# A change to a kernel

A Trainium2 kernel in raw Bass. Each change is traced through the code before it is run; then its result is given, and at the end why.

## The inputs

From the reference program:

~~~python
kernel_name = 'mk_decoder_preln_d4_seqx_r8_82c281'
~~~

The reference program's inputs, by name, type and shape:

~~~text
x: float32 [16, 128, 128]
ctx_1024: float32 [16, 77, 128]
itok_BxS2_0_2047: int32 [16, 77]
mask_SxS2_ff0: float32 [128, 77]
mask_BxS2_bf0: bool [16, 77]
L0_attn_ln1_g: float32 [128]
L0_attn_ln1_b: float32 [128]
L0_attn_ln2_g: float32 [128]
L0_attn_ln2_b: float32 [128]
L0_attn_W1: float32 [128, 512]
L0_attn_b1: float32 [512]
L0_attn_W2: float32 [512, 128]
L0_attn_b2: float32 [128]
L0_xattn_Wq: float32 [128, 128]
L0_xattn_bq: float32 [128]
L0_xattn_Wk: float32 [128, 128]
L0_xattn_bk: float32 [128]
L0_xattn_Wv: float32 [128, 128]
L0_xattn_bv: float32 [128]
L0_xattn_Wout: float32 [128, 128]
L0_xattn_bout: float32 [128]
L0_ffn_router_w: float32 [128, 8]
L0_ffn_router_b: float32 [8]
L0_ffn_w1: float32 [8, 128, 1024]
L0_ffn_b1: float32 [8, 1024]
L0_ffn_w2: float32 [8, 512, 128]
L0_ffn_b2: float32 [8, 128]
L1_attn_Wq: float32 [128, 128]
L1_attn_bq: float32 [128]
L1_attn_Wk: float32 [128, 128]
L1_attn_bk: float32 [128]
L1_attn_Wv: float32 [128, 128]
L1_attn_bv: float32 [128]
L1_attn_Wo: float32 [128, 128]
L1_attn_bo: float32 [128]
L1_xattn_Wq: float32 [128, 128]
L1_xattn_bq: float32 [128]
L1_xattn_Wk: float32 [128, 128]
L1_xattn_bk: float32 [128]
L1_xattn_Wv: float32 [128, 128]
L1_xattn_bv: float32 [128]
L1_xattn_Wo: float32 [128, 128]
L1_xattn_bo: float32 [128]
L1_ffn_qweights: int32 [6, 128, 128]
L1_ffn_scales: float32 [6, 128, 8]
L1_ffn_biases: float32 [6, 128]
L1_ffn_lora_a: float32 [6, 32, 128]
L1_ffn_lora_b: float32 [6, 128, 32]
L1_ffn_ln_gamma: float32 [3, 128]
L1_ffn_ln_beta: float32 [3, 128]
L2_attn_Wq: float32 [128, 128]
L2_attn_bq: float32 [128]
L2_attn_Wk: float32 [128, 128]
L2_attn_bk: float32 [128]
L2_attn_Wv: float32 [128, 128]
L2_attn_bv: float32 [128]
L2_attn_Wo: float32 [128, 128]
L2_attn_bo: float32 [128]
L2_attn_sample_idx: int32 [35]
L2_xattn_ln_gamma: float32 [128]
L2_xattn_ln_beta: float32 [128]
L2_xattn_w_q: float32 [128, 1024]
L2_xattn_w_kv: float32 [128, 2048]
L2_xattn_w_out: float32 [1024, 128]
L2_xattn_b_out: float32 [128]
L2_xattn_gate: float32 [1]
L2_ffn_U1: float32 [128, 32]
L2_ffn_V1: float32 [32, 512]
L2_ffn_b1: float32 [512]
L2_ffn_U2: float32 [512, 32]
L2_ffn_V2: float32 [32, 128]
L2_ffn_b2: float32 [128]
L3_attn_w_qkv: float32 [384, 128]
L3_attn_w_out: float32 [128, 128]
L3_xattn_Wk: float32 [128, 128]
L3_xattn_Wv: float32 [128, 128]
L3_xattn_bv: float32 [128]
L3_xattn_Wq: float32 [128, 128]
L3_xattn_bq: float32 [128]
L3_xattn_Wo: float32 [128, 128]
L3_xattn_bo: float32 [128]
L3_ffn_wg: float32 [8, 128]
L3_ffn_w1: float32 [8, 256, 128]
L3_ffn_w3: float32 [8, 256, 128]
L3_ffn_w2: float32 [8, 128, 256]
~~~

## The kernel

This version passes the check below. Parts that the changes do not touch are left out, as marked.

~~~python
from contextlib import ExitStack
import numpy as np
import concourse.bass as bass
from concourse import mybir
F32 = mybir.dt.float32
BF16 = mybir.dt.bfloat16
I32 = mybir.dt.int32
U8 = mybir.dt.uint8
ALU = mybir.AluOpType
ACT = mybir.ActivationFunctionType
AX = mybir.AxisListType
NB, S, D = 16, 128, 128
SC = 77
H, DH = 16, 8
U = 4
UA = 2
GA = UA * S
NG = NB // U
GT = U * S
WINDOW = 32
# ... lines 21 to 23 left out
NSAMP = 35
# ... lines 25 to 42 left out
WAT, WSPAN, _at = {}, {}, 0
for _block, _parts in WIDTHS:
    if _block == "L3_ffn":
        WHBM, WCOLS = _at + sum(n for _, n in _parts), _at
# ... lines 47 to 51 left out
    WSPAN[_block] = (_first, _at)
assert WSPAN["L3_ffn"][1] <= WSPAN["L0_ffn"][1]
COLS = [("L0a_g1", 1), ("L0a_b1", 1), ("L0a_fb", 4), ("L0x_bq", 1), ("L0x_bk", 1), ("L0x_bv", 1),
# ... lines 55 to 63 left out
    at, out = 0, {}
# ... lines 65 to 68 left out
CAT, NCOLS = offsets(COLS)
RAT, NROWS = offsets(ROWS)
KAT, NCONST = offsets(CONSTS)
NORM = dict(xg_ready=1, stats=U, moments=U, vareps=1, rstd=1, xn_ready=U, xnT_psum=1, xnT_ready=1)
HEADS = dict(xg_ready=1, stats=UA, moments=UA, vareps=1, rstd=1, xn_ready=UA, xnT_psum=1, xnT_ready=1,
             k_ready=4, v_ready=1, s_psum=8, s_max=8, s_sub=8, p_ready=8, pt_psum=8, pt_ready=8, o_psum=8,
             o_recip=UA, o_ready=UA, x_done=1)
QKV = dict(q_psum=1, q_ready=1, k_psum=1, v_psum=1, oT_psum=1, oT_ready=1, y_psum=1)
# ... lines 77 to 79 left out
def merged(*parts):
    out = {}
    for p in parts:
        for k, v in p.items():
            out[k] = out.get(k, 0) + v
    return out
LN = dict(stats=U, moments=U, vareps=1, rstd=1, xn_ready=U)
LNT = dict(xnT_psum=1, xnT_ready=1)
# ... lines 88 to 98 stand in the diff
                                      m_step=3, mT_psum=1, top=9, sel_psum=1, sel_ready=2, x_done=1)),
    "L2_attn": merged(HEADS, QKV, dict(vm_psum=1, vm_ready=1, o_mix=2 * UA)),
    "L2_xattn": merged(NORM, LN, dict(ctx_ready=1, q_psum=8, q_ready=8, k_psum=8, k_ready=8, v_psum=8,
                                           v_ready=8, s_psum=16, s_max=16, s_sub=16, p_ready=16, s_sum=16,
                                           s_rec=16, s_nrm=16, pt_psum=16, pt_ready=16, o_psum=16,
                                           oT_ready=16, y_psum=1, x_done=1)),
    "L2_ffn": merged(NORM, dict(q_psum=1, q_ready=1, f_psum=4, f_ready=4, o_psum=1, oT_ready=1, y_psum=1,
                                x_done=1)),
    "L3_attn": merged(NORM, PROJ, dict(q_psum=1, q_ready=1, k_psum=2, v_ready=2, elu_min=3, elu_exp=3, k_ready=2,
                                       s_psum=U, kv_ready=2 * U, o_psum=U, o_recip=2 * U, o_ready=U)),
    "L3_xattn": merged(NORM, PROJ, dict(ctx_ready=1, q_psum=1, q_ready=1, k_psum=1, k_ready=1, v_psum=1,
                                        v_ready=1, s_psum=1, s_max=1, s_sub=1, p_ready=1, s_sum=1, s_rec=1,
# ... lines 111 to 116 left out
NAMES = sorted({k for d in PER.values() for k in d})
BASE, _sum = {}, {n: 0 for n in NAMES}
_sum["x_done"] = 4
for _b in BLOCKS:
    BASE[_b] = dict(_sum)
    for _k, _v in PER[_b].items():
        _sum[_k] += GROUPS[_b] * _v
def build(nc, io):
    with ExitStack() as ctx:
        def sb(name, shape, dt=F32):
            return ctx.enter_context(nc.sbuf_tensor(name, shape, dt))
        def psum(name, shape, dt=F32):
# ... lines 129 to 134 stand in the diff
        setup_g = ctx.enter_context(nc.semaphore("setup_g"))
        setup_a = ctx.enter_context(nc.semaphore("setup_a"))
        lora_psum = ctx.enter_context(nc.semaphore("lora_psum"))
        passed_v = ctx.enter_context(nc.semaphore("passed_v"))
        passed_t = ctx.enter_context(nc.semaphore("passed_t"))
        stored = ctx.enter_context(nc.semaphore("stored"))
# ... lines 141 to 148 left out
        w_all = sb("w_all", [128, WCOLS])
        consts = sb("consts", [128, NCONST])
        cols = sb("cols", [128, NCOLS])
        rows = sb("rows", [1, NROWS])
        x = sb("x", [128, NB * D])
        ctxT = sb("ctxT", [128, NB * SC])
        ones = sb("ones", [128, 128])
        mean_w = sb("mean_w", [128, 128])
        neghalf = sb("neghalf", [128, U])
        window_bf = sb("window_bf", [128, S], BF16)
# ... lines 159 to 165 stand in the diff
        pad_u8 = pad_words[:, :].bitcast(U8)
        cmask = sb("cmask", [128, NB * SC])
        idx_i = sb("idx_i", [128, NSAMP], I32)
        idx_f = sb("idx_f", [128, 2, NSAMP])
        onehot = sb("onehot", [128, NSAMP])
        wt = sb("wt", [128, 768])
# ... lines 172 to 181 left out
        kTr = sb("kTr", [128, GT])
        kTx = sb("kTx", [128, U, 4, S])
        vx = sb("vx", [128, U, H, DH + 1])
# ... lines 185 to 192 stand in the diff
        on = sb("on", [128, GT])
        oT = sb("oT", [128, GT])
        on2, oT2 = on[:, 0:GA], oT[:, 0:GA]
        ctxg = sb("ctxg", [128, U * SC])
        ctxa = ctxg[:, :].rearrange("p (a k) -> p a k", a=2)
        xna, xnTa, qTa = [t[:, :].rearrange("p (a k) -> p a k", a=2) for t in (xn, xnT, qT)]
# ... lines 199 to 204 stand in the diff
        rm = sb("rm", [128, 6, U])
        xsT = sb("xsT", [128, U * NSAMP])
# ... lines 207 to 217 left out
        hold = w_all[:, WAT["L2x_wkv"][0]:WAT["L2x_wkv"][0] + NB * D]
        assert 8 * GT + 8 * U * SC <= 7168 and a0 + 7168 + U * 1024 <= WSPAN["L0_ffn"][1]
        ps = psum("ps", [128, 8, 512])
        psS = [ps[:, 0:2, :], ps[:, 2:4, :]]
        psT = ps[:, 4:6, :]
        psA, psB = ps[:, 6, :], ps[:, 7, :]
        bankS, bankT, bankM = [ps[:, 0, :], ps[:, 1, :]], [ps[:, 2, :], ps[:, 3, :]], [ps[:, 6, :], ps[:, 7, :]]
        bankO = [ps[:, 4, :], ps[:, 5, :]]
        def w(name, a=0, b=None):
            at, n = WAT[name]
            return w_all[:, at + a:at + (n if b is None else b)]
        def col(name, i=0):
            return cols[:, CAT[name][0] + i:CAT[name][0] + i + 1]
# ... lines 231 to 233 left out
        def const(name):
            at, n = KAT[name]
            return consts[:, at:at + n]
        ident, bdiag, bdiag16 = const("ident"), const("bdiag"), const("bdiag16")
        heads4, rank, part = const("heads4"), const("rank"), const("part")
        ones_row = ones[0:1, 0:128]
# ... lines 240 to 253 stand in the diff
            sp.dma_start(g2b[:, 1, :], io["ln2_b"].partition_broadcast(128)).then_inc(small_in, 16)
            sp.dma_start(gate[:, 0:1], io["gate"].partition_broadcast(128)).then_inc(small_in, 16)
# ... lines 256 to 263 stand in the diff
            a, z = WSPAN["L2_xattn"]
            sp.dma_start(w_all[:, a:z], io["w"][:, a:z]).then_inc(loaded["L2_xattn"], 16)
            sp.wait_ge(sem["x_done"], BASE["L2_ffn"]["x_done"])
            a, z = WSPAN["L3_ffn"]
            sp.dma_start(w_all[:, a:z], io["w"][:, WCOLS:WHBM]).then_inc(loaded["L3_ffn"], 16)
            sp.wait_ge(sem["x_done"], _sum["x_done"])
            sp.dma_start(io["out"], x[:, :]).then_inc(stored, 16)
            sp.wait_ge(stored, 16)
        def norm_dve(dve, at, r, src, dst, after=None):
# ... lines 273 to 285 left out
                                        ALU.subtract, ALU.mult).then_inc(sem["xn_ready"], 1)
# ... lines 287 to 308 left out
            nc.scalar.copy(dst[:, :], psA[:, :]).then_inc(sem["xnT_ready"], 1)
# ... lines 310 to 339 left out
        def turn_pe(pe, c, at, t):
            pe.wait_ge(*at("p_ready", t + 1))
            if at.has(t - 1):
                pe.wait_ge(*at("pt_ready", t - 1))
            for j in range(4):
# ... lines 345 to 359 stand in the diff
                                       vx[0:c.nk, UA * par + u, h, :], start=True, stop=True)
            ins.then_inc(sem["o_psum"], 1)
        def flip_next_pe(pe, c, nxt, o):
            for u in range(UA):
# ... lines 364 to 376 stand in the diff
            else:
                keys = xt
# ... lines 379 to 391 stand in the diff
            ins.then_inc(sem["v_psum"], 1)
        def mean_next_pe(pe, c, nxt, o):
            pe.wait_ge(*nxt("v_ready", 1))
            pe.wait_ge(*nxt("q_ready", 1))
            for u in range(UA):
                ins = nc.tensor.matmul(bankM[0][:, u * 128:(u + 1) * 128], mean_w[:, :],
                                       vx[:, UA * o + u, :, 0:DH], start=True, stop=True)
# ... lines 399 to 404 stand in the diff
        def out_pe(pe, c, prev):
            pe.wait_ge(*prev("oT_ready", 1))
            for u in range(UA):
                dst = bankO[1][:, u * S:(u + 1) * S]
                nc.tensor.matmul(dst, oT2[:, u * S:(u + 1) * S], w(c.pre + "_wo"), start=True, stop=False)
                ins = nc.tensor.matmul(dst, ones_row, row(c.pre + "_bo"), start=False, stop=True)
# ... lines 411 to 470 stand in the diff
            mx = smx[:, t % 2, 0:4]
            dve.wait_ge(*cur("s_psum", t + 1))
            if c.mask:
                m = cmask[:, bass.ts(cur.g * UA + u, SC)].unsqueeze(1).broadcast_to([128, 4, SC])
                nc.vector.tensor_tensor(sv, sv, m, ALU.add).then_inc(sem["s_mask"], 1)
                dve.wait_ge(*cur("s_mask", t + 1))
            nc.vector.tensor_reduce(mx, sv, AX.X, ALU.max).then_inc(sem["s_max"], 1)
            dve.wait_ge(*cur("s_max", t + 1))
            if cur.has(t - 3):
                dve.wait_ge(*cur("pt_psum", t - 3))
            nc.vector.tensor_tensor(p4[:, t % 4, 0:4 * c.nk].rearrange("p (j k) -> p j k", j=4), sv,
                                    mx.unsqueeze(2).broadcast_to([128, 4, c.nk]),
                                    ALU.subtract).then_inc(sem["s_sub"], 1)
        def finish_dve(dve, c, at, u):
            dve.wait_ge(*at("o_psum", 4 * u + 4))
            ov = bankO[u][:, 0:H * (DH + 1)].rearrange("p (h e) -> p h e", h=H)
            nc.vector.reciprocal(rec[:, u, :], ov[:, :, DH]).then_inc(sem["o_recip"], 1)
            dve.wait_ge(*at("o_recip", u + 1))
            dv = on2[:, u * S:(u + 1) * S]
            dh = dv.rearrange("p (h e) -> p h e", h=H)
            rb = rec[:, u, :].unsqueeze(2).broadcast_to([128, H, DH])
            if c.kind == "top":
                nc.vector.tensor_tensor(rec[:, u, :], rec[:, u, :], sel_all[:, 0, bass.ts(at.g * UA + u, H)],
                                        ALU.mult).then_inc(sem["o_mix"], 1)
                dve.wait_ge(*at("o_mix", 2 * u + 1))
                nc.vector.tensor_tensor(dh, ov[:, :, 0:DH], rb, ALU.mult).then_inc(sem["o_mix"], 1)
                dve.wait_ge(*at("o_mix", 2 * u + 2))
                nc.vector.tensor_tensor(dv, dv, vmean[at.par][:, u * S:(u + 1) * S],
                                        ALU.add).then_inc(sem["o_ready"], 1)
            else:
                nc.vector.tensor_tensor(dh, ov[:, :, 0:DH], rb, ALU.mult).then_inc(sem["o_ready"], 1)
        def load_next_dve(dve, c, nxt, cur):
# ... lines 503 to 507 left out
            nc.vector.tensor_copy(xg[:, 0:GA], x[:, bass.ts(nxt.g, GA)]).then_inc(sem["xg_ready"], 1)
# ... lines 509 to 511 left out
            dve.wait_ge(*nxt("stats", UA))
# ... lines 513 to 515 left out
            dve.wait_ge(*nxt("moments", UA))
            nc.vector.tensor_scalar(ve[:, 0:UA], mv[:, 0:UA, 1], EPS, None, ALU.add).then_inc(sem["vareps"], 1)
        def norm_next_dve(dve, c, nxt, o):
            dve.wait_ge(*nxt("rstd", 1))
# ... lines 520 to 564 stand in the diff
                                    bankM[0][:, 0:GA].rearrange("p (n e) -> p n e", e=DH),
                                    sel_all[:, 1, bass.ts(nxt.g, UA * H)].unsqueeze(2).broadcast_to([128, UA * H, DH]),
                                    ALU.mult).then_inc(sem["vm_ready"], 1)
        def group_dve(dve, c, cur, prev, nxt, par):
# ... lines 569 to 596 stand in the diff
                    if nxt.has(-1, per=1):
                        pool.wait_ge(*nxt("v_psum", -1))
                    nc.gpsimd.tensor_copy(ctxa[:, 1 - par, :],
# ... lines 600 to 605 stand in the diff
                return Counts(block_name, g, par)
            body(eng, c, None, None, counts(0, 0), 1)
            body(eng, c, counts(0, 0), None, counts(1, 1), 0)
            with eng.Fori(0, (n - 2) // 2) as i:
                for k in range(2):
                    par = (1 + k) % 2
                    body(eng, c, counts(2 * i + (k + 1), par), counts(2 * i + k, 1 - par),
                         counts(2 * i + (k + 2), 1 - par), par)
# ... lines 614 to 619 stand in the diff
            "L1_attn": Heads("L1a", S, kind="rope"),
            "L1_xattn": Heads("L1x", SC, kind="cross"),
            "L2_attn": Heads("L2a", S, kind="top"),
# ... lines 623 to 626 left out
        def project_pe(pe, at, wo, bo):
            pe.wait_ge(*at("o_ready", U))
# ... lines 629 to 632 left out
        def rows_pe(pe, at, lhs, wo, bo, ready, dst=psA):
# ... lines 634 to 642 left out
                nc.scalar.copy(oT[:, :], psB[:, :]).then_inc(sem["oT_ready"], 1)
            else:
                nc.scalar.activation(oT[:, :], psB[:, :], ACT.Identity, bias=bv).then_inc(sem["oT_ready"], 1)
        def residual_dve(dve, at, g, k=1, bank=psA):
            dve.wait_ge(*at("y_psum", k))
            nc.vector.tensor_tensor(x[:, bass.ts(g, GT)], xg[:, :], bank[:, :], ALU.add).then_inc(sem["x_done"], 1)
# ... lines 649 to 674 left out
            nc.vector.tensor_copy(on[:, :], hold[:, bass.ts(g, GT)]).then_inc(sem["hold_ready"], 1)
# ... lines 676 to 682 left out
            nc.vector.tensor_tensor(v3, v3, gain, ALU.mult).then_inc(sem["x_done"], 1)
            dve.wait_ge(*at("x_done", 1))
            nc.vector.tensor_tensor(v3, v3, shift, ALU.add).then_inc(sem["x_done"], 1)
            dve.wait_ge(*at("x_done", 2))
            nc.vector.tensor_tensor(x[:, bass.ts(g, GT)], xg[:, :], xn[:, :], ALU.add).then_inc(sem["x_done"], 1)
# ... lines 688 to 752 left out
                nc.vector.tensor_copy(x[:, bass.ts(g, GT)], acc[:, :]).then_inc(sem["x_done"], 1)
# ... lines 754 to 865 left out
            nc.vector.tensor_tensor(x[:, bass.ts(g, GT)], xg[:, :], xn[:, :], ALU.add).then_inc(sem["x_done"], 1)
# ... lines 867 to 922 left out
            nc.vector.tensor_copy(cand[:, 0, :], psT[0:U * H, 0, 0:S]).then_inc(sem["top"], 1)
# ... lines 924 to 926 left out
                nc.vector.max(top8[:, r, :], cand[:, r, :]).then_inc(sem["top"], 1)
                dve.wait_ge(*at("top", 2 + 2 * r))
                met_dve(dve)
                nc.vector.match_replace(cand[:, r + 1, :], top8[:, r, :], cand[:, r, :], GONE).then_inc(sem["top"], 1)
# ... lines 931 to 937 left out
            nc.vector.match_replace(cand[:, 4, :], top8[:, 3, :], cand[:, 3, :], GONE).then_inc(sem["top"], 1)
            dve.wait_ge(*at("top", 8))
            nc.vector.tensor_scalar(cand[:, 4, :], cand[:, 4, :], GONE, None, ALU.is_equal).then_inc(sem["top"], 1)
# ... lines 941 to 946 left out
            dve.sem_inc(sem["x_done"], 1)
# ... lines 948 to 953 left out
                                 start=True, stop=True).then_inc(sem["k_psum"], 1)
# ... lines 955 to 960 left out
                                 stop=True).then_inc(sem["v_psum"], 1)
# ... lines 962 to 967 left out
                                 start=True, stop=True).then_inc(sem["q_psum"], 1)
# ... lines 969 to 1002 left out
                ins.then_inc(sem["o_psum"], 1)
# ... lines 1004 to 1023 left out
                nc.scalar.copy(kT8[:, b, :], psS[0][:, b % 2, 0:U * SC]).then_inc(sem["k_ready"], 1)
# ... lines 1025 to 1027 left out
                nc.scalar.copy(v8[0:SC, u, c * 512:(c + 1) * 512], psS[1][0:SC, c, :]).then_inc(sem["v_ready"], 1)
# ... lines 1029 to 1033 left out
                nc.scalar.mul(qT8[:, b, :], psT[:, b % 2, :], float(DX) ** -0.5).then_inc(sem["q_ready"], 1)
# ... lines 1035 to 1039 left out
                    nc.scalar.activation(pv, pv, ACT.Exp).then_inc(sem["p_ready"], 1)
# ... lines 1041 to 1052 left out
                    nc.scalar.copy(dst, psB[:, 0:256]).then_inc(sem["oT_ready"], 1)
# ... lines 1054 to 1068 left out
                                        ALU.subtract).then_inc(sem["s_sub"], 1)
# ... lines 1070 to 1086 left out
                                           in1=xg[:, :], op0=ALU.mult, op1=ALU.add).then_inc(sem["x_done"], 1)
# ... lines 1088 to 1103 left out
            ins.then_inc(sem["o_psum"], 1)
# ... lines 1105 to 1112 left out
            nc.scalar.copy(qT[0:32, :], psB[0:32, :]).then_inc(sem["q_ready"], 1)
# ... lines 1114 to 1118 left out
            nc.scalar.copy(oT[0:32, :], psB[0:32, :]).then_inc(sem["oT_ready"], 1)
# ... lines 1120 to 1130 left out
                ins.then_inc(sem["k_psum"], 1)
# ... lines 1132 to 1145 left out
                                 kvm[:, u % 2, :], start=True, stop=True).then_inc(sem["o_psum"], 1)
# ... lines 1147 to 1155 left out
                nc.scalar.copy(dst, src).then_inc(sem["v_ready"], 1)
# ... lines 1157 to 1170 left out
                                           op0=ALU.max, op1=ALU.add).then_inc(sem["q_ready"], 1)
# ... lines 1172 to 1178 left out
                                               op0=ALU.max, op1=ALU.add).then_inc(sem["k_ready"], 1)
# ... lines 1180 to 1196 left out
                                        ALU.mult).then_inc(sem["o_ready"], 1)
# ... lines 1198 to 1201 left out
                             stop=True).then_inc(sem["k_psum"], 1)
# ... lines 1203 to 1205 left out
            ins.then_inc(sem["v_psum"], 1)
# ... lines 1207 to 1228 left out
            nc.scalar.copy(kTr[:, 0:U * SC], psS[0][:, 0, 0:U * SC]).then_inc(sem["k_ready"], 1)
            act.wait_ge(*at("v_psum", 1))
            nc.scalar.copy(xm[0:SC, :], psS[1][0:SC, 0, :]).then_inc(sem["v_ready"], 1)
# ... lines 1232 to 1236 left out
                                 scale=float(np.float32(1.0) / np.sqrt(np.float32(D)))).then_inc(sem["p_ready"], 1)
# ... lines 1238 to 1240 left out
        def l3_xattn_dve(dve, at, g):
# ... lines 1242 to 1248 left out
                                    ALU.subtract).then_inc(sem["s_sub"], 1)
# ... lines 1250 to 1254 left out
            nc.vector.tensor_tensor(pv, pv, rec[:, 0, 4:8].unsqueeze(2).broadcast_to([128, U, SC]),
                                    ALU.mult).then_inc(sem["s_nrm"], 1)
            residual_dve(dve, at, g)
        PROGRAM = {
# ... lines 1259 to 1265 left out
            "L3_xattn": (l3_xattn_pe, l3_xattn_act, l3_xattn_dve, cross_pool),
            "L3_ffn": (l3_ffn_pe, l3_ffn_act, l3_ffn_dve, norm_only_pool),
# ... lines 1268 to 1284 stand in the diff
                    run_heads(pe, b, HEADS_PROGRAM[0], HEADS_OF[b])
                    continue
                with pe.Fori(0, NG) as g:
# ... lines 1288 to 1308 stand in the diff
                with pool.Fori(0, NG) as g:
                    PROGRAM[b][3](pool, Counts(b, g), g)
# ... lines 1311 to 1350 stand in the diff
                with dve.Fori(0, NG) as g:
                    PROGRAM[b][2](dve, Counts(b, g), g)
# ... lines 1353 to 1358 left out
def shape_constants():
    i = np.arange(128)
    cos = np.ones((128, S), np.float32)
    sin = np.zeros((128, S), np.float32)
# ... lines 1363 to 1371 left out
        ident=np.eye(128), bdiag=(i[:, None] // DH == i[None, :] // DH),
        bdiag16=(i[:, None] // DH == np.arange(H)[None, :]), heads4=((i[:, None] // DH) % 4 == np.arange(4)[None, :]),
        heads4s=((i[:, None] // DH) % 4 == np.arange(4)[None, :]) * SCALE8, cos=cos, sin=sin, window=np.where(np.abs(i[:, None] - i[None, :]) <= WINDOW, 0.0, -1e9),
# ... lines 1375 to 1442 left out
~~~

## The check

Each version is built for the chip and then run in the instruction-level simulator with its race detector on. The run must end, and the outputs must be finite and agree with the reference within bounds. A version can fail by a data race, a semaphore race, a deadlock, NaN or inf, wrong values, a read of memory that it has not written, or a refusal by the build. The simulator fills memory that was never written with NaN and refuses most reads of bytes that still belong to an earlier tile.

## Change 1, to the kernel above

~~~diff
--- before.py
+++ after.py
@@ -88,11 +88,11 @@
 EXPERTS0 = dict(gv_psum=E0 * 4, sg_ready=E0 * 4, h_ready=E0 * 4, ye_psum=E0, acc=E0 * U)
 EXPERTS3 = dict(gv_psum=E3 * 2, sg_ready=E3 * 2, h_ready=E3 * 2, ye_psum=E3, acc=E3 * U)
 PER = {
-    "L0_attn": HEADS,
+    "L0_attn": merged(HEADS, dict(hold_ready=1)),
     "L0_attn_ff": merged(NORM, LN, dict(hold_ready=1, f_psum=4, f_ready=4, y_psum=1, x_done=3)),
     "L0_xattn": merged(HEADS, QKV, dict(ctx_ready=1, s_mask=8)),
     "L0_ffn": merged(NORM, EXPERTS0, dict(r_psum=1, r_step=5, x_done=1)),
-    "L1_attn": merged(HEADS, {k: v for k, v in QKV.items() if k != "q_ready"}, dict(rope=6)),
+    "L1_attn": merged(HEADS, {k: v for k, v in QKV.items() if k != "q_ready"}, dict(rope=6, k_psum=1)),
     "L1_xattn": merged(HEADS, QKV, dict(ctx_ready=1)),
     "L1_ffn": merged(NORM, times(LN, 3), times(LNT, 5), dict(y_psum=6, h_res=3, x_done=1)),
     "L2_attn_pick": merged(NORM, dict(q_psum=1, q_ready=1, smp_psum=2, smp_ready=5, smps_psum=4, smp_red=16,
@@ -129,6 +129,7 @@
             return ctx.enter_context(nc.psum_tensor(name, shape, dt))
         sem = {n: ctx.enter_context(nc.semaphore(n)) for n in NAMES}
         loaded = {b: ctx.enter_context(nc.semaphore("loaded_" + b)) for b in LOADS}
+        first_in = ctx.enter_context(nc.semaphore("first_in"))
         small_in = ctx.enter_context(nc.semaphore("small_in"))
         x_in = ctx.enter_context(nc.semaphore("x_in"))
         setup_v = ctx.enter_context(nc.semaphore("setup_v"))
@@ -159,7 +160,7 @@
         ident_bf = sb("ident_bf", [128, 128], BF16)
         g2b = sb("g2b", [128, 2, D])
         gate = sb("gate", [128, 2])
-        kbias = cols[:, CAT["L0x_bk"][0]:CAT["L0x_bk"][0] + 1]
+        kb4 = sb("kb4", [128, 3, 4])
         heads4s = consts[:, KAT["heads4s"][0]:KAT["heads4s"][0] + 4]
         amask = sb("amask", [128, SC])
         pad_words = sb("pad_words", [128, NB * SC // 4], I32)
@@ -185,8 +186,6 @@
         smx = sb("smx", [128, 2, 8])
         p = sb("p", [128, 2, 8 * S])
         pT = sb("pT", [128, 2, 8, S])
-        qw = pT[:, 0, 0:6, :].rearrange("p j s -> p (j s)").bitcast(I32)
-        scl = pT[:, 1, 0:6, :].rearrange("p j s -> p (j s)")
         p4 = p[:, :, :].rearrange("p a (b k) -> p (a b) k", b=2)
         pT4 = pT[:, :, :, :].rearrange("p a (b j) s -> p (a b) j s", b=2)
         rec = sb("rec", [128, 2, H])
@@ -199,6 +198,8 @@
         fT = sb("fT", [128, 2, 4, GT])
         rope1, rope2 = fT[:, 1, 0:2, :], fT[:, 1, 2:4, :]
         sg = sb("sg", [128, 2, GT])
+        qw = wt[:, :].bitcast(I32)
+        scl = sg[:, :, :].rearrange("p a t -> p (a t)")[:, 0:768]
         acc = sb("acc", [128, GT])
         gates = sb("gates", [128, U, 8])
         rt = sb("rt", [128, 6, U, 8])
@@ -240,14 +241,16 @@
         def un(t, u):
             return t[:, u * 128:(u + 1) * 128]
         block = ctx.enter_context(nc.Block())
-        NSMALL = 13
+        SMALL = 11
+        SETUP_G = 13
         @block.sync
         def _(sp):
+            sp.dma_start(consts[:, :], io["consts"]).then_inc(first_in, 16)
             sp.dma_start(x[:, :], io["x"]).then_inc(x_in, 16)
-            sp.dma_start(consts[:, :], io["consts"]).then_inc(small_in, 16)
             sp.dma_start(cols[:, :], io["cols"]).then_inc(small_in, 16)
             sp.dma_start(rows[:, :], io["rows"]).then_inc(small_in, 16)
-            sp.dma_start(ctxT[:, :], io["ctxT"]).then_inc(small_in, 16)
+            a, z = WSPAN["L0_attn"]
+            sp.dma_start(w_all[:, a:z], io["w"][:, a:z]).then_inc(loaded["L0_attn"], 16)
             sp.dma_start(amask[:, :], io["amask"]).then_inc(small_in, 16)
             sp.dma_start(pad_words[:, :], io["pad"].partition_broadcast(128)).then_inc(small_in, 16)
             sp.dma_start(g2b[:, 0, :], io["ln2_g"].partition_broadcast(128)).then_inc(small_in, 16)
@@ -256,8 +259,9 @@
             sp.dma_start(idx_i[:, :], io["idx"].partition_broadcast(128)).then_inc(small_in, 16)
             sp.dma_start(qw, io["qw"]).then_inc(small_in, 16)
             sp.dma_start(scl, io["scl"]).then_inc(small_in, 16)
+            sp.dma_start(ctxT[:, :], io["ctxT"]).then_inc(small_in, 16)
             for b in LOADS:
-                if b not in ("L2_xattn", "L3_ffn"):
+                if b not in ("L0_attn", "L2_xattn", "L3_ffn"):
                     a, z = WSPAN[b]
                     sp.dma_start(w_all[:, a:z], io["w"][:, a:z]).then_inc(loaded[b], 16)
             sp.wait_ge(sem["x_done"], BASE["L0_xattn"]["x_done"])
@@ -345,15 +349,13 @@
                 ins = nc.tensor.transpose(bankT[t % 2][0:c.nk, j * S:(j + 1) * S],
                                           p4[:, t % 4, j * c.nk:(j + 1) * c.nk], ident)
             ins.then_inc(sem["pt_psum"], 1)
-        def value_pe(pe, c, at, par, t, nxt=None):
+        def value_pe(pe, c, at, par, t):
             u, quarter = divmod(t, 4)
             pe.wait_ge(*at("pt_ready", t + 1))
             if t == 0:
                 pe.wait_ge(*at("v_ready", 1))
             if t == 4 and c.project and at.has(0):
                 pe.wait_ge(*at("x_done", 0))
-            if t == 4 and c.kind == "rope" and nxt:
-                pe.wait_ge(*nxt("rope", 6))
             for j in range(4):
                 h = 4 * quarter + j
                 ins = nc.tensor.matmul(bankO[u][:, h * (DH + 1):(h + 1) * (DH + 1)], pT4[0:c.nk, t % 4, j, :],
@@ -364,13 +366,11 @@
                 pe.wait_ge(*nxt("xn_ready", u + 1))
                 ins = nc.tensor.transpose(bankM[0][:, u * S:(u + 1) * S], xna[:, o, u * S:(u + 1) * S], ident)
             ins.then_inc(sem["xnT_psum"], 1)
-        def project_next_pe(pe, c, nxt, prev, o):
+        def project_next_pe(pe, c, nxt, o):
             if c.window:
                 return
             pe.wait_ge(*nxt("xnT_ready", 1))
             xt = xnTa[:, o, :]
-            if prev:
-                pe.wait_ge(*prev("oT_ready", 1))
             if c.cross:
                 pe.wait_ge(*nxt("ctx_ready", 1))
                 keys = ctxa[:, o, :]
@@ -379,13 +379,15 @@
             nc.tensor.matmul(bankM[1][:, 0:UA * c.nk], w(c.pre + "_wk"), keys, start=True,
                              stop=True).then_inc(sem["k_psum"], 1)
             if c.kind == "rope":
-                nc.tensor.matmul(bankM[1][:, 256:512], w("L1a_wkr"), keys, start=True, stop=True)
-                nc.tensor.matmul(bankM[0][:, 256:512], w("L1a_wq"), xt, start=True, stop=True)
-                nc.tensor.matmul(bankO[1][:, 256:512], w("L1a_wqr"), xt, start=True,
-                                 stop=True).then_inc(sem["q_psum"], 1)
-            else:
-                nc.tensor.matmul(bankM[0][:, 256:512], w(c.pre + "_wq"), xt, start=True,
-                                 stop=True).then_inc(sem["q_psum"], 1)
+                nc.tensor.matmul(bankM[1][:, 256:512], w("L1a_wkr"), keys, start=True,
+                                 stop=True).then_inc(sem["k_psum"], 1)
+                nc.tensor.matmul(bankM[0][:, 0:256], w("L1a_wqr"), xt, start=True, stop=True)
+            nc.tensor.matmul(bankM[0][:, 256:512], w(c.pre + "_wq"), xt, start=True,
+                             stop=True).then_inc(sem["q_psum"], 1)
+            if c.kind != "rope":
+                values_next_pe(pe, c, nxt, o)
+        def values_next_pe(pe, c, nxt, o):
+            keys = ctxa[:, o, :] if c.cross else xnTa[:, o, :]
             for u in range(UA):
                 ins = nc.tensor.matmul(bankM[0][0:c.nk, u * 128:(u + 1) * 128], keys[:, u * c.nk:(u + 1) * c.nk],
                                        w(c.pre + "_wv"), start=True, stop=True)
@@ -399,6 +401,10 @@
             ins.then_inc(sem["vm_psum"], 1)
         def turn_out_pe(pe, c, prev, nxt):
             pe.wait_ge(*prev("o_ready", UA))
+            if nxt and c.kind == "rope":
+                pe.wait_ge(*nxt("rope", 3))
+            elif nxt:
+                pe.wait_ge(*nxt("k_ready", 4))
             for u in range(UA):
                 ins = nc.tensor.transpose(bankM[1][:, u * S:(u + 1) * S], on2[:, u * S:(u + 1) * S], ident)
             ins.then_inc(sem["oT_psum"], 1)
@@ -411,60 +417,90 @@
             ins.then_inc(sem["y_psum"], 1)
         def group_pe(pe, c, cur, prev, nxt, par):
             for t in range(8):
+                if t == 6 and prev and c.project:
+                    turn_out_pe(pe, c, prev, nxt)
                 if cur:
                     score_pe(pe, c, cur, par, t)
-                if t >= 2 and cur:
-                    turn_pe(pe, c, cur, t - 2)
-                if t < 2 and prev:
-                    turn_pe(pe, c, prev, t + 6)
                 if t >= 3 and cur:
-                    value_pe(pe, c, cur, par, t - 3, nxt)
+                    turn_pe(pe, c, cur, t - 3)
                 if t < 3 and prev:
-                    value_pe(pe, c, prev, 1 - par, t + 5)
-                if t == 4 and nxt:
+                    turn_pe(pe, c, prev, t + 5)
+                if t >= 5 and cur:
+                    value_pe(pe, c, cur, par, t - 5)
+                if t < 5 and prev:
+                    value_pe(pe, c, prev, 1 - par, t + 3)
+                if t == 2 and nxt:
                     flip_next_pe(pe, c, nxt, 1 - par)
-                if t == 4 and prev and c.project:
-                    turn_out_pe(pe, c, prev, nxt)
-                if t == 5 and nxt:
-                    project_next_pe(pe, c, nxt, prev, 1 - par)
-                if t == 5 and prev and c.project:
-                    out_pe(pe, c, prev)
+                if t == 3 and nxt:
+                    project_next_pe(pe, c, nxt, 1 - par)
+                if t == 6 and nxt and c.kind == "rope":
+                    pe.wait_ge(*nxt("rope", 6))
+                    values_next_pe(pe, c, nxt, 1 - par)
                 if t == 6 and nxt and c.kind == "top":
                     mean_next_pe(pe, c, nxt, 1 - par)
+                if t == 7 and prev and c.project:
+                    out_pe(pe, c, prev)
+        def v2(t, n=S):
+            return t.rearrange("p (u k) -> p u k", u=UA)
+        def expand_next_act(act, c, nxt, o, js):
+            dst = kTx[:, UA * o:UA * o + UA, :, :]
+            for j in js:
+                if c.window:
+                    src, scale, bias = v2(xnTa[:, o, :]), heads4, 0.0
+                elif c.kind == "rope":
+                    src, scale, bias = v2(rope1[:, 1, 0:GA]), heads4, 0.0
+                else:
+                    b = KBIAS.index(c.pre)
+                    src, scale, bias = v2(bankM[1][:, 0:UA * c.nk]), heads4s if c.mask else heads4, kb4[:, b, j:j + 1]
+                nc.scalar.activation(dst[:, :, j, 0:c.nk], src, ACT.Identity, bias=bias,
+                                     scale=scale[:, j:j + 1]).then_inc(sem["k_ready"], 1)
         def group_act(act, c, cur, prev, nxt, par):
             o = 1 - par
+            expand_at = 5 if c.kind == "rope" else 4
             for t in range(8):
-                if cur:
-                    act.wait_ge(*cur("s_sub", t + 1))
-                    pv = p4[:, t % 4, 0:4 * c.nk]
-                    nc.scalar.activation(pv, pv, ACT.Exp, scale=c.scale).then_inc(sem["p_ready"], 1)
-                at, i = (cur, t - 2) if t >= 2 else (prev, t + 6)
+                at, i = (cur, t - 3) if t >= 3 else (prev, t + 5)
                 if at:
                     act.wait_ge(*at("pt_psum", i + 1))
                     if at.has(i - 3):
                         act.wait_ge(*at("o_psum", i - 3))
                     nc.scalar.copy(pT4[0:c.nk, i % 4, :, :].rearrange("p j s -> p (j s)"),
                                    bankT[i % 2][0:c.nk, :]).then_inc(sem["pt_ready"], 1)
-                if t == 4 and nxt:
+                if cur:
+                    act.wait_ge(*cur("s_sub", t + 1))
+                    pv = p4[:, t % 4, 0:4 * c.nk]
+                    nc.scalar.activation(pv, pv, ACT.Exp, scale=c.scale).then_inc(sem["p_ready"], 1)
+                if t == 2 and nxt:
                     act.wait_ge(*nxt("xnT_psum", 1))
                     nc.scalar.copy(xnTa[:, o, :], bankM[0][:, 0:GA]).then_inc(sem["xnT_ready"], 1)
+                if t == 4 and nxt and c.kind in ("cross", "top"):
+                    act.wait_ge(*nxt("v_psum", 1))
+                    nc.scalar.activation(qTa[:, o, :], bankM[0][:, 256:512], ACT.Identity,
+                                         bias=col(c.pre + "_bq")).then_inc(sem["q_ready"], 1)
+                if nxt and expand_at <= t < expand_at + 2:
+                    if t == expand_at:
+                        if c.window:
+                            act.wait_ge(*nxt("xnT_ready", 1))
+                        elif c.kind == "rope":
+                            act.wait_ge(*nxt("rope", 3))
+                        else:
+                            act.wait_ge(*nxt("k_psum", 1))
+                    a = 2 * (t - expand_at)
+                    expand_next_act(act, c, nxt, o, (a, a + 1))
+                if t == (7 if c.kind == "rope" else 5) and nxt:
+                    if prev:
+                        act.wait_ge(*prev("o_psum", 8))
                     if c.window:
-                        nc.scalar.copy(vx[:, UA * o:UA * o + UA, :, 0:DH].rearrange("p u h e -> p (u h) e"),
-                                       xna[:, o, :].rearrange("p (n e) -> p n e", e=DH)).then_inc(sem["v_ready"], 1)
-                if t == 4 and prev and c.project:
+                        act.wait_ge(*nxt("xn_ready", UA))
+                        src = xna[:, o, :]
+                    else:
+                        act.wait_ge(*nxt("v_psum", 1))
+                        src = bankM[0][0:c.nk, 0:GA]
+                    nc.scalar.copy(vx[0:c.nk, UA * o:UA * o + UA, :, 0:DH].rearrange("p u h e -> p (u h) e"),
+                                   src.rearrange("p (n e) -> p n e", e=DH)).then_inc(sem["v_ready"], 1)
+                if t == 6 and prev and c.project:
                     act.wait_ge(*prev("oT_psum", 1))
                     nc.scalar.activation(oT2[:, :], bankM[1][:, 0:GA], ACT.Identity,
                                          bias=col(c.pre + "_bv")).then_inc(sem["oT_ready"], 1)
-                if t == (7 if c.kind == "rope" else 5) and nxt and not c.window:
-                    act.wait_ge(*nxt("v_psum", 1))
-                    if c.kind == "rope":
-                        act.wait_ge(*nxt("rope", 6))
-                    else:
-                        nc.scalar.activation(qTa[:, o, :], bankM[0][:, 256:512], ACT.Identity,
-                                             bias=col(c.pre + "_bq")).then_inc(sem["q_ready"], 1)
-                    nc.scalar.copy(vx[0:c.nk, UA * o:UA * o + UA, :, 0:DH].rearrange("p u h e -> p (u h) e"),
-                                   bankM[0][0:c.nk, 0:GA].rearrange("p (n e) -> p n e", e=DH)
-                                   ).then_inc(sem["v_ready"], 1)
         def softmax_dve(dve, c, cur, t):
             u = t // 4
             sv = bankS[t % 2][:, 0:4 * c.nk].rearrange("p (j k) -> p j k", j=4)
@@ -520,45 +556,22 @@
             for u in range(UA):
                 nc.vector.tensor_scalar(xna[:, o, u * S:(u + 1) * S], xg[:, u * S:(u + 1) * S], mv[:, u, 0:1],
                                         rstd[:, u:u + 1], ALU.subtract, ALU.mult).then_inc(sem["xn_ready"], 1)
-        def v2(t, n=S):
-            return t.rearrange("p (u k) -> p u k", u=UA)
-        def expand_next_dve(dve, c, nxt, o):
-            dst = kTx[:, UA * o:UA * o + UA, :, :]
-            if c.window:
-                dve.wait_ge(*nxt("xnT_ready", 1))
-                for j in range(4):
-                    nc.vector.tensor_scalar(dst[:, :, j, :], v2(xnTa[:, o, :]), heads4[:, j:j + 1], None,
-                                            ALU.mult).then_inc(sem["k_ready"], 1)
-            elif c.kind == "rope":
-                cosb = const("cos").unsqueeze(1).broadcast_to([128, UA, S])
-                sinb = const("sin").unsqueeze(1).broadcast_to([128, UA, S])
+        def rope_next_dve(dve, c, nxt, o, q):
+            cosb = const("cos").unsqueeze(1).broadcast_to([128, UA, S])
+            sinb = const("sin").unsqueeze(1).broadcast_to([128, UA, S])
+            if q:
                 dve.wait_ge(*nxt("q_psum", 1))
-                dve.wait_ge(*nxt("v_psum", 1))
-                k = 0
-                for bank, rbank, a, b, q in ((bankM[1][:, 0:256], bankM[1], "L1a_bk", "L1a_bkr", 1),
-                                             (bankM[0][:, 256:512], bankO[1], "L1a_bq", "L1a_bqr", 0)):
-                    nc.vector.scalar_tensor_tensor(out=v2(rope1[:, q, 0:GA]), in0=v2(bank), scalar=col(a),
-                                                   in1=cosb, op0=ALU.add, op1=ALU.mult).then_inc(sem["rope"], 1)
-                    nc.vector.scalar_tensor_tensor(out=v2(rope2[:, q, 0:GA]), in0=v2(rbank[:, 256:512]), scalar=col(b),
-                                                   in1=sinb, op0=ALU.add, op1=ALU.mult).then_inc(sem["rope"], 1)
-                    dve.wait_ge(*nxt("rope", k + 2))
-                    to = rope1[:, 1, 0:GA] if q else qTa[:, o, :]
-                    nc.vector.tensor_tensor(to, rope1[:, q, 0:GA], rope2[:, q, 0:GA], ALU.add).then_inc(sem["rope"], 1)
-                    k += 3
-                dve.wait_ge(*nxt("rope", 6))
-                for j in range(4):
-                    nc.vector.tensor_scalar(dst[:, :, j, :], v2(rope1[:, 1, 0:GA]), heads4[:, j:j + 1], None,
-                                            ALU.mult).then_inc(sem["k_ready"], 1)
+                bank, rbank, a, b, k, to = bankM[0][:, 256:512], bankM[0][:, 0:256], "L1a_bq", "L1a_bqr", 3, qTa[:, o, :]
             else:
-                dve.wait_ge(*nxt("k_psum", 1))
-                for j in range(4):
-                    if c.mask:
-                        nc.vector.tensor_scalar(dst[:, :, j, 0:c.nk], v2(bankM[1][:, 0:UA * c.nk]), kbias[:, 0:1],
-                                                heads4s[:, j:j + 1], ALU.add, ALU.mult).then_inc(sem["k_ready"], 1)
-                    else:
-                        nc.vector.tensor_scalar(dst[:, :, j, 0:c.nk], v2(bankM[1][:, 0:UA * c.nk]),
-                                                col(c.pre + "_bk"), heads4[:, j:j + 1], ALU.add,
-                                                ALU.mult).then_inc(sem["k_ready"], 1)
+                dve.wait_ge(*nxt("k_psum", 2))
+                bank, rbank, a, b, k, to = (bankM[1][:, 0:256], bankM[1][:, 256:512], "L1a_bk", "L1a_bkr", 0,
+                                            rope1[:, 1, 0:GA])
+            nc.vector.scalar_tensor_tensor(out=v2(rope1[:, 0, 0:GA]), in0=v2(bank),
+                                           scalar=col(a), in1=cosb, op0=ALU.add, op1=ALU.mult).then_inc(sem["rope"], 1)
+            nc.vector.scalar_tensor_tensor(out=v2(rope2[:, q, 0:GA]), in0=v2(rbank), scalar=col(b),
+                                           in1=sinb, op0=ALU.add, op1=ALU.mult).then_inc(sem["rope"], 1)
+            dve.wait_ge(*nxt("rope", k + 2))
+            nc.vector.tensor_tensor(to, rope1[:, 0, 0:GA], rope2[:, q, 0:GA], ALU.add).then_inc(sem["rope"], 1)
         def mean_next_dve(dve, c, nxt, o):
             dve.wait_ge(*nxt("vm_psum", 1))
             nc.vector.tensor_tensor(vmean[o].rearrange("p (n e) -> p n e", e=DH),
@@ -569,28 +582,29 @@
             for t in range(8):
                 if cur:
                     softmax_dve(dve, c, cur, t)
-                if t == 2 and nxt:
+                if t == 0 and nxt:
                     load_next_dve(dve, c, nxt, cur)
-                if t == 3 and prev:
+                if t == 1 and prev:
+                    finish_dve(dve, c, prev, 0)
+                if t == 1 and nxt:
+                    norm_next_dve(dve, c, nxt, 1 - par)
+                if t in (4, 5) and nxt and c.kind == "rope":
+                    if t == 5:
+                        dve.wait_ge(*nxt("rope", 3))
+                    rope_next_dve(dve, c, nxt, 1 - par, t - 4)
+                if t == 5 and prev:
                     finish_dve(dve, c, prev, 1)
-                    if c.window:
-                        dve.wait_ge(*prev("o_ready", UA))
-                        nc.vector.tensor_tensor(hold[:, bass.ts(prev.g, GA)], on2[:, :], xna[:, 1 - par, :],
-                                                ALU.add).then_inc(sem["x_done"], 1)
-                if t == 3 and nxt:
-                    if c.window and prev:
-                        dve.wait_ge(*prev("x_done", 1))
-                    norm_next_dve(dve, c, nxt, 1 - par)
-                if t == 6 and prev and c.project:
+                if t == 6 and prev and c.window:
+                    dve.wait_ge(*prev("o_ready", UA))
+                    dve.wait_ge(*prev("hold_ready", 1))
+                    hs = hold[:, bass.ts(prev.g, GA)]
+                    nc.vector.tensor_tensor(hs, hs, on2[:, :], ALU.add).then_inc(sem["x_done"], 1)
+                if t == 7 and nxt and c.kind == "top":
+                    mean_next_dve(dve, c, nxt, 1 - par)
+                if t == 7 and prev and c.project:
                     dve.wait_ge(*prev("y_psum", 1))
                     xs = x[:, bass.ts(prev.g, GA)]
                     nc.vector.tensor_tensor(xs, xs, bankO[1][:, 0:GA], ALU.add).then_inc(sem["x_done"], 1)
-                if t == 6 and nxt:
-                    expand_next_dve(dve, c, nxt, 1 - par)
-                if t == 7 and cur:
-                    finish_dve(dve, c, cur, 0)
-                if t == 7 and nxt and c.kind == "top":
-                    mean_next_dve(dve, c, nxt, 1 - par)
         def group_pool(pool, c, cur, prev, nxt, par):
             if nxt:
                 if c.cross:
@@ -600,6 +614,10 @@
                                           ctxT[:, bass.ts(nxt.g, UA * SC)]).then_inc(sem["ctx_ready"], 1)
                 pool.wait_ge(*nxt("vareps", 1))
                 nc.gpsimd.tensor_tensor(rstd[:, 0:UA], ve[:, 0:UA], neghalf[:, 0:UA], ALU.pow).then_inc(sem["rstd"], 1)
+                if c.window:
+                    pool.wait_ge(*nxt("xn_ready", UA))
+                    nc.gpsimd.tensor_copy(hold[:, bass.ts(nxt.g, GA)],
+                                          xna[:, 1 - par, :]).then_inc(sem["hold_ready"], 1)
         def run_heads(eng, block_name, body, c):
             n = GROUPS[block_name]
             def counts(g, par):
@@ -614,6 +632,7 @@
             last = (n - 1) % 2
             body(eng, c, counts(n - 1, last), counts(n - 2, 1 - last), None, last)
             body(eng, c, None, counts(n - 1, last), None, 1 - last)
+        KBIAS = ["L0x", "L1x", "L2a"]
         HEADS_OF = {
             "L0_attn": Heads("L0a", S, 1.0, "window"),
             "L0_xattn": Heads("L0x", SC, 1.0, "cross", mask=True),
@@ -1268,17 +1287,25 @@
         }
         @block.tensor
         def _(pe):
-            pe.wait_ge(small_in, 16 * 12)
-            pe.wait_ge(loaded["L1_ffn"], 16)
+            pe.wait_ge(first_in, 16)
             pe.wait_ge(setup_v, 1)
-            for i in range(6):
-                bank = psS[i // 4][:, 0, (i % 4) * 128:(i % 4) * 128 + 128]
-                ins = nc.tensor.matmul(bank, w("L1f_la", i * 128, i * 128 + 128)[0:32, :],
-                                       w("L1f_lb", i * 128, i * 128 + 128)[0:32, :], start=True, stop=True)
-            ins.then_inc(lora_psum, 1)
+            pe.wait_ge(setup_g, 1)
             for b in BLOCKS:
-                if b in loaded:
+                if b == "L0_attn_ff":
+                    pe.wait_ge(small_in, 16 * SMALL)
+                if b == "L1_ffn":
                     pe.wait_ge(loaded[b], 16)
+                    pe.wait_ge(sem["x_done"], BASE[b]["x_done"])
+                    for i in range(6):
+                        bank = psS[i // 4][:, 0, (i % 4) * 128:(i % 4) * 128 + 128]
+                        ins = nc.tensor.matmul(bank, w("L1f_la", i * 128, i * 128 + 128)[0:32, :],
+                                               w("L1f_lb", i * 128, i * 128 + 128)[0:32, :], start=True, stop=True)
+                    ins.then_inc(lora_psum, 1)
+                    pe.wait_ge(setup_v, 3)
+                if b in loaded and b != "L0_attn":
+                    pe.wait_ge(loaded[b], 16)
+                if b == "L0_attn_ff":
+                    pe.wait_ge(loaded["L0_attn"], 16)
                 if b == "L2_attn_pick":
                     pe.wait_ge(loaded["L2_attn"], 16)
                 if b in HEADS_OF:
@@ -1288,21 +1315,53 @@
                     PROGRAM[b][0](pe, Counts(b, g), g)
         @block.scalar
         def _(act):
-            act.wait_ge(small_in, 16 * 12)
-            nc.scalar.activation(gate[:, 1:2], gate[:, 0:1], ACT.Tanh).then_inc(setup_a, 1)
-            act.wait_ge(setup_v, 1)
+            act.wait_ge(first_in, 16)
+            act.wait_ge(setup_g, 1)
             for b in BLOCKS:
+                if b == "L0_attn_ff":
+                    act.wait_ge(small_in, 16 * SMALL)
+                    nc.scalar.activation(gate[:, 1:2], gate[:, 0:1], ACT.Tanh).then_inc(setup_a, 1)
+                if b == "L0_xattn":
+                    act.wait_ge(setup_g, SETUP_G)
                 if b in HEADS_OF:
                     run_heads(act, b, HEADS_PROGRAM[1], HEADS_OF[b])
                     continue
                 with act.Fori(0, NG) as g:
                     PROGRAM[b][1](act, Counts(b, g), g)
+        def setup_pool(pool):
+            pool.wait_ge(small_in, 16 * SMALL)
+            for i, pre in enumerate(KBIAS):
+                h4 = heads4s if pre == "L0x" else heads4
+                nc.gpsimd.tensor_scalar(kb4[:, i, :], h4, col(pre + "_bk"), None, ALU.mult).then_inc(setup_g, 1)
+            nc.gpsimd.tensor_scalar(cmask[:, :], pad_u8, -3.0e38, 4.0, ALU.mult, ALU.mult).then_inc(setup_g, 1)
+            pool.wait_ge(setup_g, 5)
+            nc.gpsimd.tensor_tensor(cmask[:, :].rearrange("p (b k) -> p b k", b=NB),
+                                    cmask[:, :].rearrange("p (b k) -> p b k", b=NB),
+                                    amask[:, :].unsqueeze(1).broadcast_to([128, NB, SC]),
+                                    ALU.add).then_inc(setup_g, 1)
+            nc.gpsimd.tensor_copy(idx_f[:, 0, :], idx_i[:, :]).then_inc(setup_g, 1)
+            pool.wait_ge(setup_g, 7)
+            nc.gpsimd.tensor_scalar(idx_f[:, 1, :], idx_f[:, 0, :], 0.0, float(S), ALU.is_lt,
+                                    ALU.mult).then_inc(setup_g, 1)
+            pool.wait_ge(setup_g, 8)
+            nc.gpsimd.tensor_tensor(idx_f[:, 0, :], idx_f[:, 0, :], idx_f[:, 1, :], ALU.add).then_inc(setup_g, 1)
+            pool.wait_ge(setup_g, 9)
+            nc.gpsimd.tensor_scalar(idx_f[:, 1, :], idx_f[:, 0, :], 0.0, float(S - 1), ALU.max,
+                                    ALU.min).then_inc(setup_g, 1)
+            pool.wait_ge(setup_g, 10)
+            nc.gpsimd.tensor_scalar(onehot[:, :], idx_f[:, 1, :], part, None, ALU.is_equal).then_inc(setup_g, 1)
+            nc.gpsimd.tensor_scalar(wt[:, :], qw, 1.0 / 7.5, -1.0, ALU.mult, ALU.add).then_inc(setup_g, 1)
+            pool.wait_ge(setup_g, 12)
+            nc.gpsimd.tensor_tensor(wt[:, :], wt[:, :], scl, ALU.mult).then_inc(setup_g, 1)
         @block.gpsimd
         def _(pool):
-            nc.gpsimd.memset(neghalf[:, :], -0.5).then_inc(setup_g, 1)
+            nc.gpsimd.memset(neghalf[:, :], -0.5)
+            nc.gpsimd.memset(mean_w[:, :], 1.0 / S)
+            nc.gpsimd.memset(vx[:, :, :, :], 1.0).then_inc(setup_g, 1)
             pool.wait_ge(setup_g, 1)
-            pool.wait_ge(small_in, 16 * 12)
             for b in BLOCKS:
+                if b == "L0_attn_ff":
+                    setup_pool(pool)
                 if b in HEADS_OF:
                     run_heads(pool, b, HEADS_PROGRAM[3], HEADS_OF[b])
                     continue
@@ -1311,40 +1370,23 @@
         @block.vector
         def _(dve):
             nc.vector.memset(ones[:, :], 1.0)
-            nc.vector.memset(mean_w[:, :], 1.0 / S)
-            dve.wait_ge(small_in, 16 * 12)
+            dve.wait_ge(first_in, 16)
             nc.vector.tensor_copy(window_bf[:, :], const("window"))
-            nc.vector.tensor_copy(ident_bf[:, :], ident)
-            nc.vector.memset(vx[:, :, :, :], 1.0).then_inc(setup_v, 1)
-            nc.vector.tensor_scalar(cmask[:, :], pad_u8, -3.0e38, 4.0, ALU.mult, ALU.mult).then_inc(setup_v, 1)
-            dve.wait_ge(setup_v, 2)
-            nc.vector.tensor_tensor(cmask[:, :].rearrange("p (b k) -> p b k", b=NB),
-                                    cmask[:, :].rearrange("p (b k) -> p b k", b=NB),
-                                    amask[:, :].unsqueeze(1).broadcast_to([128, NB, SC]),
-                                    ALU.add).then_inc(setup_v, 1)
-            nc.vector.tensor_copy(idx_f[:, 0, :], idx_i[:, :]).then_inc(setup_v, 1)
-            dve.wait_ge(setup_v, 4)
-            nc.vector.tensor_scalar(idx_f[:, 1, :], idx_f[:, 0, :], 0.0, float(S), ALU.is_lt,
-                                    ALU.mult).then_inc(setup_v, 1)
-            dve.wait_ge(setup_v, 5)
-            nc.vector.tensor_tensor(idx_f[:, 0, :], idx_f[:, 0, :], idx_f[:, 1, :], ALU.add).then_inc(setup_v, 1)
-            dve.wait_ge(setup_v, 6)
-            nc.vector.tensor_scalar(idx_f[:, 1, :], idx_f[:, 0, :], 0.0, float(S - 1), ALU.max,
-                                    ALU.min).then_inc(setup_v, 1)
-            dve.wait_ge(setup_v, 7)
-            nc.vector.tensor_scalar(onehot[:, :], idx_f[:, 1, :], part, None, ALU.is_equal).then_inc(setup_v, 1)
-            nc.vector.tensor_scalar(wt[:, :], qw, 1.0 / 7.5, -1.0, ALU.mult, ALU.add).then_inc(setup_v, 1)
-            dve.wait_ge(setup_v, 9)
-            nc.vector.tensor_tensor(wt[:, :], wt[:, :], scl, ALU.mult).then_inc(setup_v, 1)
-            dve.wait_ge(setup_v, 10)
-            dve.wait_ge(lora_psum, 1)
-            nc.vector.tensor_tensor(wt[:, 0:512], wt[:, 0:512], psS[0][:, 0, :], ALU.add)
-            nc.vector.tensor_tensor(wt[:, 512:768], wt[:, 512:768], psS[1][:, 0, 0:256], ALU.add).then_inc(setup_v, 1)
-            dve.wait_ge(setup_v, 11)
-            dve.wait_ge(setup_a, 1)
+            nc.vector.tensor_copy(ident_bf[:, :], ident).then_inc(setup_v, 1)
+            dve.wait_ge(setup_g, 1)
             dve.wait_ge(x_in, 16)
             dve.sem_inc(sem["x_done"], 4)
             for b in BLOCKS:
+                if b == "L0_attn_ff":
+                    dve.wait_ge(small_in, 16 * SMALL)
+                    dve.wait_ge(setup_a, 1)
+                if b == "L0_xattn":
+                    dve.wait_ge(setup_g, SETUP_G)
+                if b == "L1_ffn":
+                    dve.wait_ge(lora_psum, 1)
+                    nc.vector.tensor_tensor(wt[:, 0:512], wt[:, 0:512], psS[0][:, 0, :], ALU.add).then_inc(setup_v, 1)
+                    nc.vector.tensor_tensor(wt[:, 512:768], wt[:, 512:768], psS[1][:, 0, 0:256],
+                                            ALU.add).then_inc(setup_v, 1)
                 if b in HEADS_OF:
                     run_heads(dve, b, HEADS_PROGRAM[2], HEADS_OF[b])
                     continue
~~~

### Trace

1. Hunks in order.
- PER: `L0_attn` gains `hold_ready=1`; `L1_attn` gains `k_psum=1`.
- Semaphore `first_in` and tensor `kb4` [128,3,4] are added, and `kbias` goes. `qw` moves from `pT` to `wt`, `scl` from `pT` to `sg`.
- Sync block: consts moves to `first_in`, `L0_attn` weights load early, and ctxT loads late.
- `value_pe`, `project_next_pe`, `values_next_pe` and `turn_out_pe` change; rope now uses bankM only.
- `group_pe`: turn lags 3 and value lags 5; flip moves to t=2, project to t=3, turn_out to t=6, out to t=7.
- `group_act`: copy comes before exp, and k expansion and v copy move to ACT.
- DVE: finish is at t=1 and t=5, and rope is at t=4 and t=5. Pool fills `hold`.
- Setup moves to Pool (`setup_g` up to 13); the lora matmuls move to L1_ffn.

2. Small DMA count. cols, rows, amask, pad, g2b twice, gate, idx, qw, scl and ctxT make 11, which matches `SMALL = 11`. `setup_pool` reads heads4 and `part` from consts without a `first_in` wait. Pool has already waited on `vareps` in L0_attn, which DVE raises after `dve.wait_ge(first_in, 16)`; that closes it.

3. `setup_g`. The memsets give 1, kb4 gives 4, cmask 5, the add 6, the idx copy 7, then 8, 9, 10, onehot 11, wt 12 and the product 13. The internal waits 5, 7, 8, 9, 10 and 12 match, and ACT and DVE wait for 13 before L0_xattn. Only the third memset increments. By the Trainium skill's GPSIMD page each Q7 core runs its shares in order and completion joins all eight, so count 1 covers all three.

4. Lora. `setup_v` is 1 after `ident_bf`, and two DVE adds make 3. PE waits for x_done, fills banks 0 and 2, raises `lora_psum`, then waits for 3. DVE has already raised every x_done below that base, so there is no cycle. `wt` was finished at 13. Whether L0_attn_ff touches `sg` or `wt` is in lines left out.

5. kb4 arithmetic: scale·k + scale·bk equals (k+bk)·scale, with heads4s for L0x and heads4 for the others. Both operands are [128,1] SBUF pointers, which ACTIVATE accepts.

6. Rings in the steady state. PE slot t does score t, turn t-3, value t-5. DVE softmax t waits for `pt_psum` t-3, meaning turn t-4, done at PE slot t-1. ACT copy i waits for `o_psum` i-3, meaning value i-4 at PE slot i+1, while the copy sits at slot i+3. No deadlock appears in the first, middle or drain trip.

7. bankO. Value (n,0) writes bankO[0] at body n, t=5, after score 5; DVE finished (n-1,0) at t=1. The exact score wait is in lines left out, but turn (n,2), just before it, waits for `p_ready` 3, hence `s_sub` 3 at DVE slot 2, which is later than that finish. Value (n,4) writes bankO[1] at body n+1, t=1. Turn (n,6) before it waits for `p_ready` 7, which follows DVE slot 6 and thus the finish at slot 5. Projected kinds also wait for x_done. This is ordered.

8. bankM[1]. ACT (or DVE for rope) reads k; `turn_out_pe` then waits for `k_ready` 4 or `rope` 3 before overwriting. The next projection comes after `out_pe` waited for `oT_ready`. In body 1, with no prev, turn (0,0) and the score's use of kTx precede the projection. The q read on ACT waits for `v_psum`, so it does not share bank 6 with the v matmuls. Rope v matmuls wait for `rope` 6.

9. vx and on2. ACT writes vx for nxt after `prev("o_psum", 8)`, past the last reader of that half. on2 is rewritten at DVE t=1, after the previous body's residual waited for `y_psum`. Window `hold` is copied by Pool, then added by DVE after `hold_ready`. Per-group increments match PER: k_psum 2 and rope 6.

10. bankM[0] (bank 6) between groups. Does flip for the next group wait for ACT's v copy of the group before? `flip_next_pe` waits only for `nxt("xn_ready", u + 1)`. In a middle body n, the v copy of group n sits at ACT body n-1, t=5 (t=7 for rope). PE at body n, t=2 issues value (n-1,5) before flip, and that waits for `pt_ready` 6, which ACT raises in body n, t=0, after the v copy. The middle trips are ordered.

11. The same for body 1 (cur=0, prev=None, nxt=1). Slots 0 to 2 issue only score 0, 1 and 2, because turn and value of prev are skipped and turn (0,0) stands at t=3. Flip at t=2 transposes into `bankM[0][:, 0:256]`. Group 0's v copy, `src = bankM[0][0:c.nk, 0:GA]`, runs on ACT in body 0. For cross, at t=5, it follows `expand_next_act`, so `k_ready` 4 rises before the copy. q_ready is earlier still. PE's first wait on `v_ready` for cross is `value_pe` t=0, at slot 5.

12. Could DVE carry the order? xn_ready for group 1 comes from `norm_next_dve`, which waits for `rstd` from Pool, which waits for `vareps`. Softmax 0 and 1 wait for `s_psum`, `s_max` and perhaps `s_mask`. None comes from ACT. Pool's ctx copy waits at most on PE's v_psum. Lines 503 to 507 in `load_next_dve` and the body of `score_pe` are left out and could hold a v_ready wait, but nothing printed does. Before the change flip stood at t=4, after turn (0,0) at t=2 had waited for `p_ready` 1, an exp issued on ACT after the v copy; value (0,0) at t=3 had also waited for v_ready. The move removes that ordering.

13. Extent. Top is covered: `mean_next_pe` in body 0 waits for `v_ready`. Window reads xna rather than bankM. The exposed blocks are L0_xattn, L1_attn and L1_xattn, in body 1. The bytes overlap, and the PSUM page also forbids a PE write beside an ACT read of one bank × quadrant.

14. Weighing. Counts, setup and steady-state rings hold. The remaining fault is the unordered PE transpose against ACT's v copy in the second trip, first met in L0_xattn. On timing it would rarely collide, but a detector that goes by semaphore order should report it. A hidden wait is the main route to a pass. The forecast is a data race on bankM[0].

Verdict before the run: it fails with a data race (chance of passing: 46 in 100).

### Result

The version failed with a data race.

~~~text
PsumBankConflict: PSUM bank conflict (core 0): PE WRITE(ps) and the earlier Activation READ(ps) both use PSUM bank 6, partitions 0-31, and nothing orders them: the earlier instruction is Activation instruction #204 and engine PE is only synchronized with Activation instructions through #203.
Prior Instruction I-5136 : ACT TensorCopy wait:S[v_psum]>=1 out=[dt.float32@vx_set:[[576, 77], [9, 32], [1, 8]]] in=[dt.float32@ps_set+3072:[[4096, 77], [1, 256]]]  update:S[v_ready]++1
Current Instruction I-723 :  PE Matmult wait:S[xn_ready]>=51 out=[dt.float32@ps_set+3072:[[4096, 128], [1, 128]]] in=[dt.float32@consts_set:[[673, 128], [1, 128]], dt.float32@xn_set+256:[[512, 128], [1, 128]]] start_tensor_calc=True stop_tensor_calc=True is_transpose=True tile_size=(128, 128) tile_position=(0, 0) 
~~~

## Trying a fix

Step 11 found it: I-5136 is ACT's group 0 v copy in L0_xattn, reading bank 6; I-723, waiting for xn_ready 51 (48 + 2 + 1), is the group 1 flip. PE must wait for cur's v_ready before flipping; this also covers L1_attn and L1_xattn.

~~~diff
--- before.py
+++ after.py
@@ -431,4 +431,6 @@
                     value_pe(pe, c, prev, 1 - par, t + 3)
                 if t == 2 and nxt:
+                    if cur:
+                        pe.wait_ge(*cur("v_ready", 1))
                     flip_next_pe(pe, c, nxt, 1 - par)
                 if t == 3 and nxt:
~~~

ACT raises `v_ready` for cur in the preceding body, from work PE issued there, so the wait closes the read of bank 6 without a cycle. No count or space changes, and `value_pe` already uses the same target. In later bodies it is already met. The remaining risk is a second fault in the rope or top blocks or in the moved setup, hidden until now; the printed orderings there hold. Chance of passing: 80 in 100.

The patched version passed the check.

The run confirms the forecast: the `v_ready` wait closes the reported conflict, and no further fault showed in this check; the patched version was not run on a chip. The patch cures the fault and keeps the new schedule. It gives up only a flip that could start before group 0's v copy in body 1. The window kind did not need that wait, since its copy reads `xna`.

## Why change 1 failed

The rule is in the Trainium skill's PSUM page: TensorE writes and ScalarE reads of one bank and quadrant must be ordered. The chip does not arbitrate; overlap raises a collision and can corrupt the read. How often the timing would overlap there is not run.

Before the change the flip stood at t=4, after `value_pe` with t == 0 had waited for `v_ready`. The added wait names the reader itself, so it restores that order at the earlier slot.

The trace in hindsight. The forecast was right. Steps 11 and 12 decided it, and step 14 also placed the fault first in L0_xattn, second trip. One statement outside the race is false: step 1 says that the v copy moves to ACT, but `group_act` already issued that copy before the change, and only the k expansion moved there.

Step 12 rested on left-out lines in `score_pe` and `load_next_dve`; the result settles that they hold no wait that orders the copy. That L1_attn and L1_xattn share the fault (step 13) is likely but not run in the failing version; the patched version covers both. For top, step 13's order through `mean_next_pe` holds for the v copy. Step 10's middle-trip ordering through `pt_ready` 6 stands in the code.

To carry over. When a software-pipelined PSUM write is moved to an earlier slot, trace also the trips where `prev` is None, here the second one with `cur` set: the waits that ordered it against the last reader of that bank may sit in blocks that such a trip skips or now reaches later.
